# Rescheduling of MoE tiles, row scatters, final combines and PE filler matmuls in the attention and MoE block

A Trainium2 kernel in raw Bass, reviewed for correctness before it was run.

## The reference

~~~python
import numpy as np
import jax
import jax.numpy as jnp
def _softmax(x, axis=-1):
    return jax.nn.softmax(x, axis=axis)
def _gelu(x):
    return jax.nn.gelu(x, approximate=True)
def _silu(x):
    return jax.nn.silu(x)
def _sigmoid(x):
    return jax.nn.sigmoid(x)
def _layernorm(x, axis=-1, eps=1e-05):
    m = jnp.mean(x, axis=axis, keepdims=True)
    v = jnp.var(x, axis=axis, keepdims=True)
    return (x - m) / jnp.sqrt(v + eps)
def _scatter_add(tgt, idx, src, axis=0):
    return tgt.at[idx].add(src)
def _segment_sum(src, seg, n):
    return jax.ops.segment_sum(src, seg, n)
kernel_name = 'mk_prb_d1_jaxref_r8_d2275f'
def setup_inputs(seed: int=0):
    np.random.seed(seed)
    _w = jnp.asarray
    def _L0_attn_setup():
        import jax, jax.numpy as jnp
        import numpy as np
        B, S, E, H = (2, 256, 128, 8)
        DH = E // H
        F = DH // 2
        key = jax.random.key(seed)
        ks = jax.random.split(key, 7)
        sc = E ** (-0.5)
        return {'x': jax.random.normal(ks[0], (B, S, E), dtype=jnp.float32), 'Wq': jax.random.normal(ks[1], (E, E), dtype=jnp.float32) * sc, 'Wk': jax.random.normal(ks[2], (E, E), dtype=jnp.float32) * sc, 'Wv': jax.random.normal(ks[3], (E, E), dtype=jnp.float32) * sc, 'norm_w': jnp.ones((H, DH), dtype=jnp.float32), 'Wo': jax.random.normal(ks[4], (E, E), dtype=jnp.float32) * sc, 'bo': jnp.zeros((E,), dtype=jnp.float32), 'diff_weight': jnp.float32(0.2)}
    _L0_attn_in = _L0_attn_setup()
    def _L0_ffn_setup():
        import jax, jax.numpy as jnp
        import numpy as np
        D_MODEL, FF_DIM = (128, 256)
        N_SHARED, N_ROUTED, TOP_K = (1, 8, 2)
        BATCH, SEQ = (2, 256)
        key = jax.random.key(seed)
        ks = jax.random.split(key, 8)
        init = lambda k, shape: jax.random.normal(k, shape, jnp.float32) * 0.02
        x = jax.random.normal(ks[0], (BATCH, SEQ, D_MODEL), jnp.float32)
        Wg = init(ks[1], (D_MODEL, N_ROUTED))
        Ws1 = init(ks[2], (D_MODEL, FF_DIM))
        Ws3 = init(ks[3], (D_MODEL, FF_DIM))
        Ws2 = init(ks[4], (FF_DIM, D_MODEL))
        We1 = init(ks[5], (N_ROUTED, D_MODEL, FF_DIM))
        We3 = init(ks[6], (N_ROUTED, D_MODEL, FF_DIM))
        We2 = init(ks[7], (N_ROUTED, FF_DIM, D_MODEL))
        return {'x': x, 'Wg': Wg, 'Ws1': Ws1, 'Ws3': Ws3, 'Ws2': Ws2, 'We1': We1, 'We3': We3, 'We2': We2}
    _L0_ffn_in = _L0_ffn_setup()
    _d = {'L0_attn_x': _L0_attn_in['x'], 'L0_attn_Wq': _L0_attn_in['Wq'], 'L0_attn_Wk': _L0_attn_in['Wk'], 'L0_attn_Wv': _L0_attn_in['Wv'], 'L0_attn_norm_w': _L0_attn_in['norm_w'], 'L0_attn_Wo': _L0_attn_in['Wo'], 'L0_attn_bo': _L0_attn_in['bo'], 'L0_attn_diff_weight': _L0_attn_in['diff_weight'], 'L0_ffn_Wg': _L0_ffn_in['Wg'], 'L0_ffn_Ws1': _L0_ffn_in['Ws1'], 'L0_ffn_Ws3': _L0_ffn_in['Ws3'], 'L0_ffn_Ws2': _L0_ffn_in['Ws2'], 'L0_ffn_We1': _L0_ffn_in['We1'], 'L0_ffn_We3': _L0_ffn_in['We3'], 'L0_ffn_We2': _L0_ffn_in['We2']}
    _x0 = _d['L0_attn_x']
    _d['L0_attn_x'] = jax.random.normal(jax.random.fold_in(jax.random.key(seed), 1), (8, 512, 128), dtype=_x0.dtype)
    del _x0
    return _d
def reference(L0_attn_x, L0_attn_Wq, L0_attn_Wk, L0_attn_Wv, L0_attn_norm_w, L0_attn_Wo, L0_attn_bo, L0_attn_diff_weight, L0_ffn_Wg, L0_ffn_Ws1, L0_ffn_Ws3, L0_ffn_Ws2, L0_ffn_We1, L0_ffn_We3, L0_ffn_We2):
    def _L0_attn_ref(x, Wq, Wk, Wv, norm_w, Wo, bo, diff_weight):
        import jax, jax.numpy as jnp
        import numpy as np
        B, S, E, H = (2, 256, 128, 8)
        DH = E // H
        F = DH // 2
        b, s, e = x.shape
        qs = (x @ Wq.T).reshape(b, s, H, 2, F)
        ks_ = (x @ Wk.T).reshape(b, s, H, 2, F)
        vs = (x @ Wv.T).reshape(b, s, H, DH)
        scale = F ** (-0.5)
        scores = jnp.einsum('bqhif,bkhif->ibhqk', qs, ks_) * scale
        atts = jax.nn.softmax(scores, axis=-1)
        att = atts[0] - diff_weight * atts[1]
        o = jnp.einsum('bhqk,bkhe->bqhe', att, vs)
        eps = jnp.finfo(o.dtype).eps
        rms = jax.lax.rsqrt(jnp.mean(o * o, axis=(-2, -1), keepdims=True) + eps)
        normed = (o * rms * norm_w).reshape(b, s, e)
        return (normed @ Wo.T + bo) * (1.0 - diff_weight)
    def _L0_ffn_ref(x, Wg, Ws1, Ws3, Ws2, We1, We3, We2):
        import jax, jax.numpy as jnp
        import numpy as np
        D_MODEL, FF_DIM = (128, 256)
        N_SHARED, N_ROUTED, TOP_K = (1, 8, 2)
        BATCH, SEQ = (2, 256)
        B, S, d = x.shape
        E = Wg.shape[1]
        xf = x.reshape(-1, d)
        T = xf.shape[0]
        gates = jax.nn.sigmoid(xf @ Wg)
        vals, idx = jax.lax.top_k(gates, TOP_K)
        vals = vals / vals.sum(axis=-1, keepdims=True)
        w = jnp.zeros((T, E), x.dtype).at[jnp.arange(T)[:, None], idx].add(vals)
        shared = jax.nn.silu(xf @ Ws1) * (xf @ Ws3) @ Ws2
        h = jax.nn.silu(jnp.einsum('td,edf->tef', xf, We1)) * jnp.einsum('td,edf->tef', xf, We3)
        routed = jnp.einsum('tef,efd,te->td', h, We2, w)
        out = (shared + routed) / (N_SHARED + TOP_K)
        return out.reshape(B, S, d)
    x = L0_attn_x
    xn = _layernorm(x, axis=-1)
    x = x + _L0_attn_ref(xn, L0_attn_Wq, L0_attn_Wk, L0_attn_Wv, L0_attn_norm_w, L0_attn_Wo, L0_attn_bo, L0_attn_diff_weight) + _L0_ffn_ref(xn, L0_ffn_Wg, L0_ffn_Ws1, L0_ffn_Ws3, L0_ffn_Ws2, L0_ffn_We1, L0_ffn_We3, L0_ffn_We2)
    return x
_drawn_inputs = setup_inputs
def setup_inputs(seed=0):
    import zlib
    import numpy as np
    out = dict(_drawn_inputs(seed))
    spreads = {'L0_attn_norm_w': (1.0, 0.2), 'L0_attn_bo': (0.0, 0.1)}
    factors = {'L0_ffn_Wg': 8.0,
     'L0_ffn_Ws1': 8.0,
     'L0_ffn_Ws3': 8.0,
     'L0_ffn_Ws2': 8.0,
     'L0_ffn_We1': 8.0,
     'L0_ffn_We3': 8.0,
     'L0_ffn_We2': 8.0}
    for name, (base, spread) in spreads.items():
        noise = np.random.default_rng([zlib.crc32(name.encode()), seed]).standard_normal(out[name].shape)
        drawn = base * np.exp(spread * noise) if base else spread * noise
        out[name] = jnp.asarray(drawn.astype(out[name].dtype))
    for name, factor in factors.items():
        out[name] = (out[name] * factor).astype(out[name].dtype)
    return out
~~~

## The kernel before

This version passed the check below.

Parts that the change does not touch are left out, as marked.

~~~python
import concourse.bass as bass
from concourse import mybir
from contextlib import ExitStack
def differential_attention_moe_block(
    nc: bass.Bass,
    x_in: bass.AP,
    wqkv: bass.AP,
    wo: bass.AP,
    norm_w: bass.AP,
    bo: bass.AP,
    diff_weight: bass.AP,
    wgate: bass.AP,
    wexp: bass.AP,
    out: bass.AP,
):
    f32 = mybir.dt.float32
    f32r = mybir.dt.float32r
    bf16 = mybir.dt.bfloat16
    i32 = mybir.dt.int32
    ALU = mybir.AluOpType
    ACT = mybir.ActivationFunctionType
    AX = mybir.AxisListType.X
    BATCH, SEQ, D = x_in.shape
    P = 128
    H, DH, MAPS = 8, 16, 2
    FD = DH // MAPS
    HM = H * MAPS
    E = wgate.shape[1]
    FF = 256
    FC = FF // P
    TOPK, SHARED = 2, 1
    QT = SEQ // P
    NT = BATCH * QT
    PARTS, BAND, BANDS = 2, 32, 4
    STEP = PARTS * PARTS
    COLS = HM // BANDS
    HC = COLS // 2
    GROUPS = HM // 4
    QUADS = GROUPS * QT
    SLOTS = BATCH * QUADS
    SCALE = float(FD) ** -0.5
    LN_EPS, RMS_EPS = 1e-5, 2.0 ** -23
    VW, NP = 32, 12
    TOK = 256
    SH_TILES = BATCH * SEQ // TOK
    PIECES = BATCH * SEQ * TOPK // P + E
    RT_TILES = PIECES * P // TOK
    TILES = SH_TILES + RT_TILES
    ROWS = RT_TILES * TOK
    CMAX = BATCH * SEQ // P
    NW = 3
    POST = 7
    LEAD = 11
    RT_AT = [38 + 2 * r for r in range(RT_TILES)]
    SH_AT = [0, 2] + list(range(8, 36, 2))
    TILE_AT = sorted(SH_AT + RT_AT)
    LOAD_Y0 = RT_AT[-1] + 5
    COMBINE_AT = [SLOTS - LEAD + b for b in range(BATCH)]
    NORM_AT = [None, None] + [x - 13 for x in range(2, BATCH)]
    Z_AT = [-7, -3]
    PREFIX_AT = 4
    SCAT0 = 9
    FILLS, FILL_ROWS, FILL_EARLY = 12, 6, 6
    RING4 = 4 * (SLOTS - LEAD)
    W = D + 1
    NX = 4
    q_places, k_places = ((0, 1), (2, 3)), ((0, 2), (1, 3))
    TOKENS = BATCH * SEQ
    xs = nc.dram_tensor("xs", (ROWS, W), f32, kind="Internal").ap()
    yt = nc.dram_tensor("yt", (TOPK * TOKENS + P, D), f32, kind="Internal").ap()
    def tile_at(slot):
        return TILE_AT.index(slot) if slot in TILE_AT else None
    def routed(j):
        return RT_AT.index(TILE_AT[j]) if j is not None and TILE_AT[j] in RT_AT else None
    def shared(j):
        return SH_AT.index(TILE_AT[j]) if j is not None and TILE_AT[j] in SH_AT else None
    def tile_of(r):
        return TILE_AT.index(RT_AT[r])
    def weigh_at(slot):
        even = slot + 2 - slot % 2
        if slot % 2 == 0 or even >= SLOTS or tile_at(even) is not None:
            return even, 1
        return (even, 3) if even % 4 == 0 else (even + 1, 1)
    def rest(slot):
        return 3 if slot >= 0 and slot % 2 == 0 else 1
    def norm_at(slot):
        return NORM_AT.index(slot) if slot in NORM_AT else None
    ctx = ExitStack()
    with ctx:
        def sb(name, shape, dt=f32):
            return ctx.enter_context(nc.sbuf_tensor(name, shape, dt))
        def pb(name):
            return ctx.enter_context(nc.psum_tensor(name, [P, SEQ], f32))
        def sem(name):
            return ctx.enter_context(nc.semaphore(name))
        ident = sb("ident", [P, P])
        ident_b = sb("ident_b", [P, P], bf16)
        tri = sb("tri", [P, P])
        ones_w = sb("ones_w", [P, P])
# ... lines 100 to 111 left out
        wrt = [wrt_all[:, i * 3 * FF:(i + 1) * 3 * FF] for i in range(2 * NW)]
        base = sb("base", [P, NT, D])
        xn = sb("xn", [P, NT, W])
        xT = sb("xT", [P, BATCH, SEQ])
        stats = sb("stats", [P, NT, 6])
        mv = sb("mv", [P, NT, 2])
        ve = sb("ve", [P, NT])
        rstd = sb("rstd", [P, NT])
        nbias = sb("nbias", [P, NT])
        qparts = sb("qparts", [P, PARTS, SEQ], f32r)
        kparts = sb("kparts", [P, PARTS, SEQ], f32r)
# ... lines 123 to 144 left out
        def scratch(at, blocks):
            return wrt_all[:, at * NT * E:(at + blocks) * NT * E].rearrange("p (i e) -> p i e", e=E)
        eg, gate, hot1, hot2 = [scratch(i, 1) for i in range(4)]
        scan = [scratch(6, 2), scratch(4, 2)]
        pre = scratch(8, 1)
        cand = sb("cand", [P, NT, E])
        hot = sb("hot", [P, NT, E])
        rank = sb("rank", [P, E])
        tops = sb("tops", [P, 8, NT])
        wts = sb("wts", [P, TOPK, NT])
        step128 = sb("step128", [P, CMAX])
        cnt = sb("cnt", [P, E, CMAX])
# ... lines 157 to 161 left out
        jidx = sb("jidx", [1, PIECES], i32)
        slot_i = sb("slot_i", [P, TOPK, NT], i32)
        def y_rows(b):
            if b < BATCH // 2:
                at = TOPK * SEQ * b
                flat = xn[:, :, :].rearrange("p i d -> p (i d)")[:, at:at + TOPK * SEQ]
                return flat.rearrange("p (k t d) -> p k t d", k=TOPK, d=D)
            op = (qop[0] if b < BATCH - 2 else kop[0])[:, b % 2 * TOPK:b % 2 * TOPK + TOPK, :]
            return op.bitcast(f32).rearrange("p k (t d) -> p k t d", d=D)
        gbuf = [y_rows(b) for b in range(BATCH)]
        S = [pb(f"S{i}") for i in range(2)]
        ST = [pb(f"ST{i}") for i in range(2)]
        O = pb("O")
        F = [pb(f"F{i}") for i in range(3)]
        def st_bank(n):
            return ST[n % 2] if n < RING4 or n % 4 < 2 else S[n % 2]
        def s_bank(n):
            return S[n % 2] if n >= 4 * LEAD else (S[0], S[1], ST[0], ST[1], O)[n % 5]
        s_x = [sem(f"x_loaded{b}") for b in range(BATCH)]
        s_wqkv, s_small, s_wsh = sem("wqkv_loaded"), sem("small_loaded"), sem("wsh_loaded")
        s_id, s_idb, s_const, s_half, s_wo = sem("ident_set"), sem("ident_b_set"), sem("const_steps"), sem("half_set"), sem("wo_scaled")
        s_ones, s_v0, s_tri = sem("ones_set"), sem("v_set"), sem("tri_set")
        s_pz, s_fill, s_rset = sem("zero_rows_set"), sem("xs_filled"), sem("route_consts")
        s_ln, s_rstd, s_nb, s_xn, s_bias = sem("ln_steps"), sem("rstd_ready"), sem("nbias_ready"), sem("xn_ready"), sem("bias_added")
        s_xT, s_xTc, s_z, s_eg = sem("xT_ready"), sem("xT_copied"), sem("z_ready"), sem("gate_exp")
        s_wg0, s_zc, s_zt = sem("wg_zeroed"), sem("z_copied"), sem("z_turned")
        s_rt, s_pre, s_pc, s_sc = sem("route_steps"), sem("prefix_ready"), sem("prefix_copied"), sem("xs_scattered")
        s_q, s_k, s_v = sem("q_ready"), sem("k_ready"), sem("v_ready")
        s_q1, s_k1, s_qr, s_kr, s_vc = sem("q_hi"), sem("k_hi"), sem("q_lo"), sem("k_lo"), sem("v_copied")
        s_qf, s_kf = sem("q_full"), sem("k_full")
        s_lay = [sem("op_half0"), sem("op_half1")]
        s_s, s_mx, s_ms, s_mT, s_mc = sem("s_ready"), sem("max_done"), sem("max_parts"), sem("mT_ready"), sem("m_copied")
        s_ml = [sem("m_rows0"), sem("m_rows1")]
        s_st, s_p, s_av, s_oe = sem("st_ready"), sem("probs_ready"), sem("av_done"), sem("O_copied")
        s_ot, s_oc, s_inv, s_un = sem("oT_ready"), sem("o_all_ready"), sem("o_inv_ready"), sem("unpack_steps")
        s_ss, s_rms, s_nT, s_nc, s_pj, s_pd = sem("ss_steps"), sem("rms_ready"), sem("nT_ready"), sem("nT_copied"), sem("proj_ready"), sem("proj_added")
        s_wl = [sem(f"w_loaded{i}") for i in range(NW)]
        s_xl = [sem(f"xs_loaded{i}") for i in range(NX)]
        s_xt, s_xtc = sem("xsT_ready"), sem("xsT_copied")
        s_h1, s_h3, s_th, s_u, s_hid = sem("h1_ready"), sem("h3_ready"), sem("tanh_ready"), sem("u_ready"), sem("hid_ready")
        s_y, s_ysh, s_yc = sem("y_ready"), sem("shared_added"), sem("y_copied")
        s_ids = sem("row_ids_set")
        s_ys = [sem(f"y_scattered{i}") for i in range(2)]
        s_g = [sem(f"gathered{b}") for b in range(BATCH)]
        s_cmb, s_out = sem("combine_steps"), sem("out_stored")
        block = ctx.enter_context(nc.Block())
        LN_A = 9
        R_HOT, R_IDX, R_LOAD, R_STEPS = 14, 33, 36, 41
        R_DVE = {n: n for n in range(14)} | {19: 24, 20: 25} | {n: n + 3 for n in range(29, 41)}
        R_POOL = {n: 4 if n < 19 else 6 for n in (14, 15, 16, 17, 18, 21, 22, 23, 24, 25, 26, 27, 28)}
# ... lines 212 to 216 left out
        def _(sp):
# ... lines 218 to 237 left out
                if n >= 2:
                    sp.wait_ge(s_st, 32 * (n - 1))
                for a in range(PARTS):
                    src = a * BANDS * HC
                    sp.dma_start(mop[a::BAND, HC * hf:HC * hf + HC, :].bitcast(f32),
                                 mrows[n % 2][src:src + BANDS * HC, :]).then_inc(s_ml[hf], 16)
            def load_tile(r):
                if r == 0:
                    sp.wait_ge(s_rt, R_LOAD)
                if r >= NW:
                    sp.wait_ge(s_y, tile_of(r - NW) + 1)
                for i in range(2):
                    e = sp.value_load(jidx[0:1, 2 * r + i:2 * r + i + 1], min_val=0, max_val=E - 1)
                    sp.dma_start(wrt[2 * (r % NW) + i][:, :], wexp[bass.ds(e, 1), :, :].rearrange("e p f -> (e p) f")).then_inc(s_wl[r % NW], 16)
                if r == 0:
                    sp.wait_ge(s_sc, 16 * TOPK * NT)
                if r >= NX:
                    sp.wait_ge(s_ys[1], 16 * (r - NX + 1))
                sp.dma_start(xst[r % NX][:, :, :], xs[TOK * r:TOK * r + TOK, :].rearrange("(s p) d -> p s d", p=P)).then_inc(s_xl[r % NX], 16)
            def load_y(b):
                if b == 0:
                    sp.wait_ge(s_ys[1], 16 * RT_TILES)
                if b == BATCH // 2:
                    sp.wait_ge(s_s, 4 * QUADS * (BATCH - 1))
                    sp.wait_ge(s_st, 4 * QUADS * (BATCH - 1))
                for k in range(TOPK):
                    at = TOKENS * k + SEQ * b
                    sp.dma_start(gbuf[b][:, k, :, :], yt[at:at + SEQ, :].rearrange("(t p) d -> p t d", p=P)).then_inc(s_g[b], 16)
            def store_out(n):
                sp.wait_ge(s_cmb, 8 * (n + 1))
                sp.dma_start(out[n].rearrange("(t p) d -> p t d", p=P), base[:, QT * n:QT * n + QT, :]).then_inc(s_out, 16)
# ... lines 269 to 297 left out
            for slot in range(-LEAD, SLOTS + POST):
# ... lines 299 to 304 left out
                    lay_half(1, 0)
                if s == 13 and 2 <= b + 2 < BATCH:
                    if b >= 0:
                        sp.wait_ge(s_st, 4 * (QUADS * b + 8))
                    lay_half(b + 2, 0)
                if s == 7 and 0 <= b < BATCH:
                    lay_m(2 * b + 1)
                if s == 15 and 0 <= b + 1 < BATCH:
                    lay_m(2 * (b + 1))
                if 0 <= slot < FILLS - FILL_EARLY:
                    sp.wait_ge(s_st, 4 * slot + 1)
                    fill(FILL_EARLY + slot)
                r = routed(tile_at(slot + 3))
                if r is not None:
                    load_tile(r)
                if LOAD_Y0 <= slot < LOAD_Y0 + BATCH:
                    load_y(slot - LOAD_Y0)
                if slot - 1 in COMBINE_AT[:-1]:
                    store_out(COMBINE_AT.index(slot - 1))
            for h in range(2):
                store_last(h)
            sp.wait_ge(s_out, 16 * (BATCH + 1))
        def over(col, width):
            return col.unsqueeze(2).to_broadcast([col.shape[0], col.shape[1], width])
        @block.gpsimd
        def _(gp):
            G = nc.gpsimd
            G.memset(half[:, :], -0.5).then_inc(s_half, 1)
            G.memset(ident[:, :], 0.0).then_inc(s_id, 1)
            G.memset(ident_b[:, :], 0.0).then_inc(s_idb, 1)
            gp.wait_ge(s_id, 1)
            G.affine_select(out=ident[:, :], in_=ident[:, :], compare_op=ALU.not_equal, fill=1.0, base=0,
                            pattern=[[-1, P]], channel_multiplier=1).then_inc(s_id, 1)
            gp.wait_ge(s_idb, 1)
            G.affine_select(out=ident_b[:, :], in_=ident_b[:, :], compare_op=ALU.not_equal, fill=1.0, base=0,
                            pattern=[[-1, P]], channel_multiplier=1).then_inc(s_idb, 1)
            gp.wait_ge(s_half, 1)
# ... lines 342 to 365 left out
                gp.wait_ge(s_un, 3 * n + 1)
                G.tensor_tensor(o_sc[n % 2][:, :, :, :], o_all[n % 2][:, :, :, 0:DH],
                                o_inv[n % 2][:, :, :].unsqueeze(3).to_broadcast([P, QT, 4, DH]), ALU.mult).then_inc(s_un, 1)
                gp.wait_ge(s_un, 3 * n + 2)
                if g == 0 and b >= 2:
                    gp.wait_ge(s_nT, b - 1)
                    gp.wait_ge(s_ss, (QT + 1) * (b - 1))
                both = o_sc[n % 2][:, :, :, :].rearrange("p t (h i) e -> p t h i e", i=MAPS)
                G.tensor_tensor(o_n[b % 2][:, :, 2 * DH * g:2 * DH * (g + 1)].rearrange("p t (h e) -> p t h e", h=2),
                                both[:, :, :, 0, :], both[:, :, :, 1, :], ALU.add).then_inc(s_un, 1)
            def rms_pow(b):
                gp.wait_ge(s_ss, (QT + 1) * (b + 1))
                G.tensor_tensor(o_ss[:, 2, :], o_ss[:, 1, :], half[:, :], ALU.pow).then_inc(s_rms, 1)
            def row_ids(k):
                if k:
                    gp.wait_ge(s_sc, 16 * NT * k)
                G.iota(xn[:, :, D:W].bitcast(i32), pattern=[[P, NT], [0, 1]], base=TOKENS * k, channel_multiplier=1).then_inc(s_ids, 1)
            def scatter(n):
                k, i = n // NT, n % NT
                if n == 0:
                    gp.wait_ge(s_fill, 16 * FILLS)
                    gp.wait_ge(s_rt, R_IDX)
                    gp.wait_ge(s_xn, NT)
                if i == 0:
                    row_ids(k)
                    gp.wait_ge(s_ids, k + 2)
                G.indirect_dma_start(xs[:, :], bass.IndirectOffsetOnAxis(ap=slot_i[:, k, i:i + 1], axis=0),
                                     xn[:, i, :], None).then_inc(s_sc, 16)
            def scatter_y(r, i):
                if i == 0:
                    gp.wait_ge(s_yc, r + 1)
                    gp.wait_ge(s_xl[r % NX], 16 * (r // NX + 1))
                    if r:
                        gp.wait_ge(s_ys[1], 16 * r)
                else:
                    gp.wait_ge(s_ys[0], 16 * (r + 1))
                G.indirect_dma_start(yt[:, :], bass.IndirectOffsetOnAxis(ap=xst[r % NX][:, i, D:W].bitcast(i32), axis=0),
                                     ysb[r % 2][:, i, :], None).then_inc(s_ys[i], 16)
            def route(n):
                gp.wait_ge(s_rt, n)
                if n == 14:
                    gp.wait_ge(s_pc, 1)
                if 14 <= n < 19:
                    a, c, d = scan[(n - 14) % 2], scan[(n - 13) % 2], 1 << (n - 14)
                    G.tensor_tensor(c[:, NT:2 * NT, :], a[:, NT:2 * NT, :], a[:, NT - d:2 * NT - d, :], ALU.add).then_inc(s_rt, 1)
                if 21 <= n < 24:
                    a, c, d = ecnt[(n - 21) % 2], ecnt[(n - 20) % 2], 1 << (n - 21)
# ... lines 413 to 415 left out
                if n == 25:
                    G.tensor_tensor(cand[:, :, :], scan[1][:, NT - 1:2 * NT - 1, :],
                                    ebase[:, :].unsqueeze(1).to_broadcast([P, NT, E]), ALU.add).then_inc(s_rt, 1)
                if n == 26:
                    G.tensor_tensor(cand[:, :, :], pre[:, :, :], cand[:, :, :], ALU.add).then_inc(s_rt, 1)
# ... lines 421 to 438 left out
            G.memset(xst[0][:, 0, 0:D], 0.0).then_inc(s_pz, 1)
            G.iota(xst[0][:, 0, D:W].bitcast(i32), pattern=[[0, 1]], base=TOPK * TOKENS, channel_multiplier=1).then_inc(s_ids, 1)
            G.iota(step128[:, :], pattern=[[P, CMAX]], base=0, channel_multiplier=0,
                   allow_small_or_imprecise_dtypes=True).then_inc(s_rset, 1)
            G.iota(jrow[:, :], pattern=[[1, PIECES]], base=0, channel_multiplier=0,
                   allow_small_or_imprecise_dtypes=True).then_inc(s_rset, 1)
            for i in range(2):
                G.memset(scan[i][:, 0:NT, :], 0.0).then_inc(s_rset, 1)
                G.memset(ecnt[i][:, 0:E], 0.0).then_inc(s_rset, 1)
            constants()
# ... lines 449 to 452 left out
            for slot in range(-LEAD, SLOTS + POST):
                b, s = slot // QUADS, slot % QUADS
                x = slot + LEAD - 2
                if 0 <= x < BATCH:
                    add_bias(x)
                if s == 2 and 1 <= b < BATCH:
                    unpack(b - 1, 3)
                if s == (5 if b < BATCH else 3) and 1 <= b:
                    rms_pow(b - 1)
                if s in (6, 10, 14) and 0 <= b < BATCH:
                    unpack(b, (s - 6) // 4)
                for n in range(R_STEPS):
                    if R_POOL.get(n) == slot:
                        route(n)
                if slot >= SCAT0:
                    for i in range(2 + slot % 2):
                        if scat < TOPK * NT:
                            gp.wait_ge(s_mx, 4 * (slot + LEAD) + 1 + i)
                            scatter(scat)
                            scat += 1
                for i in (1, 0):
                    r = routed(tile_at(slot - 3 - i))
                    if r is not None:
                        scatter_y(r, i)
        @block.scalar
        def _(act):
            A = nc.scalar.activation
            def normalise(b):
                act.wait_ge(s_nb, b + 1 if b < 2 else b // 2 + 2)
                for i in range(QT * b, QT * b + QT):
                    A(xn[:, i, 0:D], base[:, i, :], ACT.Identity, bias=nbias[:, i:i + 1], scale=rstd[:, i:i + 1]).then_inc(s_xn, 1)
            def copy_xT(b):
                act.wait_ge(s_xT, b + 1)
# ... lines 486 to 561 left out
            def copy_prefix():
                act.wait_ge(s_pre, 1)
                act.wait_ge(s_rset, 6)
                A(wrt_all[:, 7 * NT * E:9 * NT * E], F[0][:, :], ACT.Copy).then_inc(s_pc, 1)
            normalise(0)
            copy_xT(0)
# ... lines 568 to 624 left out
        def _(dve):
            V = nc.vector
# ... lines 627 to 652 left out
            def route(n):
# ... lines 654 to 667 left out
                if n in (4, 10):
                    V.tensor_tensor(cand[:, :, :], cand[:, :, :], rank[:, :].unsqueeze(1).to_broadcast([P, NT, E]), ALU.mult).then_inc(s_rt, 1)
                if n == 6:
                    V.tensor_tensor(hot1[:, :, :], cand[:, :, :], over(rank1, E), ALU.is_equal).then_inc(s_rt, 1)
# ... lines 672 to 688 left out
                if n == 37:
                    V.tensor_scalar(total, total, 2.0 * (SHARED + TOPK), None, ALU.mult).then_inc(s_rt, 1)
                if n == 38:
                    V.reciprocal(inv, total).then_inc(s_rt, 1)
# ... lines 693 to 716 left out
            def row_max(slot, k):
# ... lines 718 to 720 left out
                if slot % 8 == 0 and k == 0 and slot >= 16:
                    dve.wait_ge(s_ms, 3 * (slot // 8 - 1))
                V.reduce_max(rowmax[hf][:, (k + 2) % BANDS, q // QT % HC, q % QT:q % QT + 1], s_bank(n)[:, :], AX).then_inc(s_mx, 1)
            def max_parts(n, i):
                hf = n % 2
                m = rowmax[hf][:, :, :, :].rearrange("p j c t -> p t j c")
                if i == 0:
                    dve.wait_ge(s_mx, 32 * (n + 1))
                    if n >= 2:
                        dve.wait_ge(s_mT, n - 1)
# ... lines 731 to 784 left out
            def add_proj(b):
# ... lines 786 to 790 left out
                for t in range(QT):
                    row = base[:, QT * b + t, :]
                    V.scalar_tensor_tensor(out=row, in0=F[1][:, t * P:(t + 1) * P], scalar=o_ss[:, 2, t:t + 1], in1=row,
                                           op0=ALU.mult, op1=ALU.add).then_inc(s_pd, 1)
            def combine(b):
                dve.wait_ge(s_g[b], 16 * TOPK)
                dve.wait_ge(s_rt, R_STEPS)
                dve.wait_ge(s_ysh, 2 * (b + 1))
                if b < BATCH - 1:
                    dve.wait_ge(s_pd, QT * (b + 1))
                for k in range(TOPK):
                    for t in range(QT):
                        if k:
# ... lines 804 to 823 left out
            for slot in range(-LEAD, SLOTS + POST):
                b, s = slot // QUADS, slot % QUADS
                j = tile_at(slot - 2)
                i = shared(j)
                if i is not None:
                    add_shared(j, i)
                j = tile_at(slot - 1)
                if j is not None:
                    gate_u(j)
                for k in range(4):
                    if slot + LEAD < SLOTS:
                        row_max(slot + LEAD, k)
                    for n in range(R_STEPS):
                        if R_DVE.get(n) == 4 * slot + k:
                            route(n)
                    if j is not None and k == 1:
                        gate_hid(j)
                    at = slot + LEAD - (1 if slot >= 0 else 0)
                    n = at // 8 - 1
                    if at % 8 == 0 and 0 <= n < 2 * BATCH and k == (1 if slot >= 0 else 0):
                        for i in range(3):
                            max_parts(n, i)
                    if k == 1:
                        if s == 4 and 1 <= b < BATCH:
                            squares(b - 1)
                        if s == 8 and 1 <= b < BATCH:
                            add_proj(b - 1)
                        if slot == -LEAD:
                            ln_bias(5, 6, 8)
                        if slot == -8:
                            residue_q(1)
                            residue_k(1)
                        if s == 10 and 2 <= b + 2 < BATCH:
                            residue_q(b + 2)
                        if s == 12 and 2 <= b + 2 < BATCH:
                            residue_k(b + 2)
                    if k == 3:
                        if s == 1 and b >= 1:
                            inverse(b - 1, 3)
                        if s == 1 and b == BATCH:
                            unpack_last()
                        if s in (5, 9, 13) and 0 <= b < BATCH:
                            inverse(b, (s - 5) // 4)
                        if s == 2 and b == BATCH:
                            squares(b - 1)
                        if s == 4 and b == BATCH:
                            add_proj(b - 1)
                        if slot in COMBINE_AT:
                            combine(COMBINE_AT.index(slot))
        @block.tensor
        def _(pe):
            mm, tr = nc.tensor.matmul, nc.tensor.transpose
            free = [None, None, None]
            END = SLOTS + 1
            def claim(f, s_done, value):
                if free[f] is not None:
                    pe.wait_ge(*free[f])
                free[f] = (s_done, value)
                return F[f]
            def keep_busy(n):
                for _ in range(n):
                    mm(O[:, 0:P], ident_b[:, :], ident_b[:, :], start=True, stop=True)
            def do_xT(b):
                bank = ST[1] if b == 1 else claim(0, s_xTc, b + 1)
                pe.wait_ge(s_xn, QT * (b + 1))
                for t in range(QT):
                    last = tr(bank[:, t * P:(t + 1) * P], xn[:, QT * b + t, 0:D], ident[:, :])
                last.then_inc(s_xT, 1)
            def do_q(b):
                bank = claim(1, s_qr, 1) if b == 0 else claim(1 if b == 1 else 2, s_qf, b)
                pe.wait_ge(s_xTc, b + 1)
                mm(bank[:, :], wqkvT[:, 0, :], xT[:, b, :], start=True, stop=True).then_inc(s_q, 1)
            def do_k(b):
                bank = claim(2, s_kr, 1) if b == 0 else claim(2, s_kf, b)
                mm(bank[:, :], wqkvT[:, 1, :], xT[:, b, :], start=True, stop=True).then_inc(s_k, 1)
            def do_v(b):
                bank = claim(0 if b == 0 else 2, s_vc, b + 1)
                for t in range(QT):
                    last = mm(bank[:, t * P:(t + 1) * P], xT[:, b, t * P:(t + 1) * P], wqkvT[:, 2, :], start=True, stop=True)
                last.then_inc(s_v, 1)
            def do_z(g):
                bank = claim(1, s_zc, g + 1)
                pe.wait_ge(s_xTc, 4 * (g + 1))
                for j in range(4):
                    last = mm(bank[VW * j:VW * (j + 1), :], wg[:, :], xT[:, 4 * g + j, :], start=True, stop=True, tile_position=(0, VW * j))
                last.then_inc(s_z, 1)
            def turn_z(g):
# ... lines 911 to 915 left out
            def do_prefix():
                bank = claim(0, s_pc, 1)
                pe.wait_ge(s_tri, 3)
                pe.wait_ge(s_rt, R_HOT)
                h = hot[:, :, :].rearrange("p i e -> p (i e)")
                mm(bank[:, 0:NT * E], ones_w[:, :], h, start=True, stop=True)
                mm(bank[:, NT * E:2 * NT * E], tri[:, :], h, start=True, stop=True).then_inc(s_pre, 1)
            def do_mT(n):
                bank = claim(2, s_mc, n + 1)
# ... lines 925 to 942 left out
            def do_proj(b):
# ... lines 944 to 947 left out
                for t in range(QT):
                    last = mm(bank[:, t * P:(t + 1) * P], nT[:, t * P:(t + 1) * P], woT[:, :], start=True, stop=True)
                last.then_inc(s_pj, 1)
            def score_max(slot, k):
                n = 4 * slot + k
                b, q, hf = slot // QUADS, slot % QUADS, slot // 8 % 2
                if slot % 8 == 0 and k == 0:
                    pe.wait_ge(s_lay[hf], 16 * 8 * (b + 1))
                if n >= 4 * LEAD + 2:
                    pe.wait_ge(s_mx, n - 1)
                elif n >= 4 * LEAD:
                    pe.wait_ge(s_mx, n - 3)
                elif n >= 5:
                    pe.wait_ge(s_mx, n - 4)
                c, t, at = q // QT, q % QT, (k + 2) % BANDS * BAND
                mm(s_bank(n)[:, :], qop[b % 2][at:at + BAND, c, t * P:(t + 1) * P], kop[b % 2][at:at + BAND, c, :],
                   start=True, stop=True, tile_position=(at, 0)).then_inc(s_s, 1)
            def score_exp(slot, k):
                n = 4 * slot + k
# ... lines 967 to 973 left out
                elif n >= RING4 + 2:
                    pe.wait_ge(s_mx, 4 * SLOTS)
                elif n >= 2:
                    pe.wait_ge(s_p, n - 1)
                else:
                    pe.wait_ge(s_mx, 4 * LEAD - 1 + n)
                c, t, at = q // QT, q % QT, k * BAND
                mm(st_bank(n)[:, :], kop[b % 2][at:at + BAND, c, t * P:(t + 1) * P], qop[b % 2][at:at + BAND, c, :],
                   start=True, stop=False, tile_position=(at, 0))
            def subtract_max(slot, k):
                n, c, at = 4 * slot + k, slot % QUADS // QT, k * BAND
                mm(st_bank(n)[:, :], ones_r[at:at + PARTS, :], mop[at:at + PARTS, c, :],
                   start=False, stop=True, tile_position=(at, 0)).then_inc(s_st, 1)
            def weigh(slot):
                b, g, t = slot // QUADS, slot % QUADS // QT, slot % QT
# ... lines 989 to 1001 left out
            def tokens(j):
                r, i = routed(j), shared(j)
                if r is None:
                    return xT[:, i // 2, i % 2 * TOK:i % 2 * TOK + TOK]
                return xsT[r % 2][:, :]
# ... lines 1007 to 1012 left out
            def up(j, side):
                bank = claim(side, (s_u, s_hid)[side], j + 1)
                if side == 0:
                    if j == 0:
                        pe.wait_ge(s_wsh, 16)
                    r = routed(j)
                    if r is None:
                        pe.wait_ge(s_xTc, shared(j) // 2 + 1)
                    else:
                        pe.wait_ge(s_wl[r % NW], 32 * (r // NW + 1))
                        pe.wait_ge(s_xtc, r + 1)
                for c in range(FC):
                    at = side * FF + c * P
                    if routed(j) is None:
                        last = mm(bank[:, c * TOK:(c + 1) * TOK], wsh[:, at:at + P], tokens(j), start=True, stop=True)
                    else:
                        for i in range(2):
                            last = mm(bank[:, c * TOK + i * P:c * TOK + (i + 1) * P], weights(j, i)[:, at:at + P],
                                      tokens(j)[:, i * P:(i + 1) * P], start=True, stop=True)
                last.then_inc((s_h1, s_h3)[side], 1)
            def down(j):
                r = routed(j)
                if r is None:
                    bank = claim(2, s_ysh, shared(j) + 1)
                else:
                    bank = claim(2, s_yc, r + 1)
                pe.wait_ge(s_hid, j + 1)
                for i in range(2):
                    for c in range(FC):
                        last = mm(bank[:, i * P:(i + 1) * P], hid[j % 2][:, c, i * P:(i + 1) * P],
                                  weights(j, i)[:, 2 * FF + c * P:2 * FF + (c + 1) * P], start=(c == 0), stop=(c == FC - 1))
                last.then_inc(s_y, 1)
# ... lines 1045 to 1059 left out
                    do_k(b + 2)
                if s == 12 and 1 <= b + 1 < BATCH:
                    do_v(b + 1)
            pe.wait_ge(s_idb, 2)
            keep_busy(115)
            pe.wait_ge(s_id, 2)
            do_xT(0)
            pe.wait_ge(s_wqkv, 16)
            do_q(0)
            do_k(0)
            do_xT(1)
            do_q(1)
            do_k(1)
            do_v(0)
            pe.wait_ge(s_small, 16 * 5)
            for slot in range(-LEAD, SLOTS + POST):
                b, s = slot // QUADS, slot % QUADS
                for k in range(4):
                    if slot < 0 and k == 0:
                        for i in range(4):
                            score_max(slot + LEAD, i)
                    if slot >= 0 and k % 2 == 1:
                        for i in (k - 1, k):
                            if slot < SLOTS:
                                score_exp(slot, i)
                        for i in (k - 1, k):
                            if slot + LEAD < SLOTS:
                                score_max(slot + LEAD, i)
                        for i in (k - 1, k):
                            if slot < SLOTS:
                                subtract_max(slot, i)
                    for i in (slot - 2, slot - 1):
                        if 0 <= i < SLOTS and weigh_at(i) == (slot, k):
                            weigh(i)
                    if k == 1:
                        if s == (8 if b < BATCH else 4) and b >= 1:
                            do_proj(b - 1)
                        if slot == PREFIX_AT:
                            do_prefix()
                    j = tile_at(slot)
                    if j is not None and k == 3:
                        up(j, 0)
                    j = tile_at(slot - 1)
                    if j is not None and k == 1:
                        up(j, 1)
                    if k == rest(slot):
                        x = norm_at(slot - 2)
                        if x is not None:
                            do_xT(x)
                        other(slot)
                        if slot == END:
                            keep_busy(28)
                        if slot == END + 2:
                            keep_busy(10)
                    if k == 3:
                        if slot in Z_AT:
                            do_z(Z_AT.index(slot))
                        if slot - 1 in Z_AT:
                            turn_z(Z_AT.index(slot - 1))
                        r = routed(tile_at(slot + 1))
                        if r is not None:
                            do_xsT(r)
                        j = tile_at(slot - 1)
                        if j is not None:
                            down(j)
def kernel(**inputs):
    import numpy as np
    import concourse.bacc as bacc
    from concourse.bass_utils import run_bass_kernel_spmd
    x = np.ascontiguousarray(inputs['L0_attn_x'])
    order = [0] * 128
    for h in range(8):
        for i in range(2):
            for f in range(8):
                order[h // 4 * 64 + ((h % 2 * 2 + i) * 8 + f) * 2 + h // 2 % 2] = h * 16 + i * 8 + f
# ... lines 1135 to 1146 left out
    for name, value in laid.items():
        a = np.ascontiguousarray(value)
        arrays[f"in_{name}"] = a
        args.append(nc.dram_tensor(f"in_{name}", a.shape, mybir.dt.from_np(a.dtype), kind="ExternalInput").ap())
    args.append(nc.dram_tensor("out_x", x.shape, mybir.dt.float32, kind="ExternalOutput").ap())
# ... lines 1152 to 1155 left out
~~~

## The change

The change spreads the work more evenly over the slots. Routed tiles start later, three shared-expert tiles move behind them, and the combines run directly after the y rows are loaded. The row scatters are limited to two in flight by giving each parity its own semaphore. Extra filler matmuls on O and on free F banks keep the tensor engine's clock up in the start phase and the tail.

~~~diff
--- before.py
+++ after.py
@@ -50,13 +50,13 @@
     CMAX = BATCH * SEQ // P
     NW = 3
     POST = 7
     LEAD = 11
-    RT_AT = [38 + 2 * r for r in range(RT_TILES)]
-    SH_AT = [0, 2] + list(range(8, 36, 2))
+    RT_AT = [44 + 2 * r for r in range(RT_TILES)]
+    SH_AT = [0, 2, 8, 10, 12, 14, 18, 20, 24, 26, 30, 34, 38, 116, 120, 124]
     TILE_AT = sorted(SH_AT + RT_AT)
     LOAD_Y0 = RT_AT[-1] + 5
-    COMBINE_AT = [SLOTS - LEAD + b for b in range(BATCH)]
+    COMBINE_AT = [LOAD_Y0 + 2 + b for b in range(BATCH - 1)] + [SLOTS - 1]
     NORM_AT = [None, None] + [x - 13 for x in range(2, BATCH)]
     Z_AT = [-7, -3]
     PREFIX_AT = 4
     SCAT0 = 9
@@ -184,9 +184,9 @@
         s_pz, s_fill, s_rset = sem("zero_rows_set"), sem("xs_filled"), sem("route_consts")
         s_ln, s_rstd, s_nb, s_xn, s_bias = sem("ln_steps"), sem("rstd_ready"), sem("nbias_ready"), sem("xn_ready"), sem("bias_added")
         s_xT, s_xTc, s_z, s_eg = sem("xT_ready"), sem("xT_copied"), sem("z_ready"), sem("gate_exp")
         s_wg0, s_zc, s_zt = sem("wg_zeroed"), sem("z_copied"), sem("z_turned")
-        s_rt, s_pre, s_pc, s_sc = sem("route_steps"), sem("prefix_ready"), sem("prefix_copied"), sem("xs_scattered")
+        s_rt, s_pre, s_pc, s_sc = sem("route_steps"), sem("prefix_ready"), sem("prefix_copied"), [sem(f"xs_scattered{i}") for i in range(2)]
         s_q, s_k, s_v = sem("q_ready"), sem("k_ready"), sem("v_ready")
         s_q1, s_k1, s_qr, s_kr, s_vc = sem("q_hi"), sem("k_hi"), sem("q_lo"), sem("k_lo"), sem("v_copied")
         s_qf, s_kf = sem("q_full"), sem("k_full")
         s_lay = [sem("op_half0"), sem("op_half1")]
@@ -249,9 +249,10 @@
                 for i in range(2):
                     e = sp.value_load(jidx[0:1, 2 * r + i:2 * r + i + 1], min_val=0, max_val=E - 1)
                     sp.dma_start(wrt[2 * (r % NW) + i][:, :], wexp[bass.ds(e, 1), :, :].rearrange("e p f -> (e p) f")).then_inc(s_wl[r % NW], 16)
                 if r == 0:
-                    sp.wait_ge(s_sc, 16 * TOPK * NT)
+                    for i in range(2):
+                        sp.wait_ge(s_sc[i], 16 * TOPK * NT // 2)
                 if r >= NX:
                     sp.wait_ge(s_ys[1], 16 * (r - NX + 1))
                 sp.dma_start(xst[r % NX][:, :, :], xs[TOK * r:TOK * r + TOK, :].rearrange("(s p) d -> p s d", p=P)).then_inc(s_xl[r % NX], 16)
             def load_y(b):
@@ -316,11 +317,12 @@
                     fill(FILL_EARLY + slot)
                 r = routed(tile_at(slot + 3))
                 if r is not None:
                     load_tile(r)
-                if LOAD_Y0 <= slot < LOAD_Y0 + BATCH:
-                    load_y(slot - LOAD_Y0)
-                if slot - 1 in COMBINE_AT[:-1]:
+                if LOAD_Y0 <= slot < LOAD_Y0 + BATCH // 2:
+                    load_y(2 * (slot - LOAD_Y0))
+                    load_y(2 * (slot - LOAD_Y0) + 1)
+                if slot - 1 in COMBINE_AT:
                     store_out(COMBINE_AT.index(slot - 1))
             for h in range(2):
                 store_last(h)
             sp.wait_ge(s_out, 16 * (BATCH + 1))
@@ -377,9 +379,10 @@
                 gp.wait_ge(s_ss, (QT + 1) * (b + 1))
                 G.tensor_tensor(o_ss[:, 2, :], o_ss[:, 1, :], half[:, :], ALU.pow).then_inc(s_rms, 1)
             def row_ids(k):
                 if k:
-                    gp.wait_ge(s_sc, 16 * NT * k)
+                    for i in range(2):
+                        gp.wait_ge(s_sc[i], 16 * NT // 2 * k)
                 G.iota(xn[:, :, D:W].bitcast(i32), pattern=[[P, NT], [0, 1]], base=TOKENS * k, channel_multiplier=1).then_inc(s_ids, 1)
             def scatter(n):
                 k, i = n // NT, n % NT
                 if n == 0:
@@ -388,10 +391,12 @@
                     gp.wait_ge(s_xn, NT)
                 if i == 0:
                     row_ids(k)
                     gp.wait_ge(s_ids, k + 2)
+                if n >= 2:
+                    gp.wait_ge(s_sc[n % 2], 16 * (n // 2))
                 G.indirect_dma_start(xs[:, :], bass.IndirectOffsetOnAxis(ap=slot_i[:, k, i:i + 1], axis=0),
-                                     xn[:, i, :], None).then_inc(s_sc, 16)
+                                     xn[:, i, :], None).then_inc(s_sc[n % 2], 16)
             def scatter_y(r, i):
                 if i == 0:
                     gp.wait_ge(s_yc, r + 1)
                     gp.wait_ge(s_xl[r % NX], 16 * (r // NX + 1))
@@ -464,11 +469,11 @@
                 for n in range(R_STEPS):
                     if R_POOL.get(n) == slot:
                         route(n)
                 if slot >= SCAT0:
-                    for i in range(2 + slot % 2):
+                    for i in range(2):
                         if scat < TOPK * NT:
-                            gp.wait_ge(s_mx, 4 * (slot + LEAD) + 1 + i)
+                            gp.wait_ge(s_mx, 4 * (slot + LEAD) + 1 + 2 * i)
                             scatter(scat)
                             scat += 1
                 for i in (1, 0):
                     r = routed(tile_at(slot - 3 - i))
@@ -867,10 +872,11 @@
                         if s == 2 and b == BATCH:
                             squares(b - 1)
                         if s == 4 and b == BATCH:
                             add_proj(b - 1)
-                        if slot in COMBINE_AT:
-                            combine(COMBINE_AT.index(slot))
+                        for i in range(BATCH):
+                            if COMBINE_AT[i] == slot:
+                                combine(i)
         @block.tensor
         def _(pe):
             mm, tr = nc.tensor.matmul, nc.tensor.transpose
             free = [None, None, None]
@@ -879,11 +885,13 @@
                 if free[f] is not None:
                     pe.wait_ge(*free[f])
                 free[f] = (s_done, value)
                 return F[f]
-            def keep_busy(n):
+            def keep_busy(n, f=None):
+                if f is not None and free[f] is not None:
+                    pe.wait_ge(*free[f])
                 for _ in range(n):
-                    mm(O[:, 0:P], ident_b[:, :], ident_b[:, :], start=True, stop=True)
+                    mm((O if f is None else F[f])[:, 0:P], ident_b[:, :], ident_b[:, :], start=True, stop=True)
             def do_xT(b):
                 bank = ST[1] if b == 1 else claim(0, s_xTc, b + 1)
                 pe.wait_ge(s_xn, QT * (b + 1))
                 for t in range(QT):
@@ -1071,8 +1079,9 @@
             do_q(1)
             do_k(1)
             do_v(0)
             pe.wait_ge(s_small, 16 * 5)
+            keep_busy(40)
             for slot in range(-LEAD, SLOTS + POST):
                 b, s = slot // QUADS, slot % QUADS
                 for k in range(4):
                     if slot < 0 and k == 0:
@@ -1087,8 +1096,10 @@
                                 score_max(slot + LEAD, i)
                         for i in (k - 1, k):
                             if slot < SLOTS:
                                 subtract_max(slot, i)
+                    if k == 1 and RT_AT[-1] < slot < SLOTS and slot % 4 in (2, 3):
+                        keep_busy(6, 0)
                     for i in (slot - 2, slot - 1):
                         if 0 <= i < SLOTS and weigh_at(i) == (slot, k):
                             weigh(i)
                     if k == 1:
@@ -1106,8 +1117,10 @@
                         x = norm_at(slot - 2)
                         if x is not None:
                             do_xT(x)
                         other(slot)
+                        if slot == -1:
+                            keep_busy(28, 2)
                         if slot == END:
                             keep_busy(28)
                         if slot == END + 2:
                             keep_busy(10)
@@ -1115,8 +1128,10 @@
                         if slot in Z_AT:
                             do_z(Z_AT.index(slot))
                         if slot - 1 in Z_AT:
                             turn_z(Z_AT.index(slot - 1))
+                        if RT_AT[-1] < slot < SLOTS and slot % 4 in (2, 3):
+                            keep_busy(6, 0)
                         r = routed(tile_at(slot + 1))
                         if r is not None:
                             do_xsT(r)
                         j = tile_at(slot - 1)
~~~

## The check

The check is the build for the chip, then a run in the instruction-level simulator with its race detector on. The run must end, and the outputs must be finite and agree with the reference within bounds. The ways it can end:

A. it passes
B. a data race: two accesses to the same memory (SBUF, PSUM or DRAM) that nothing orders, a PSUM bank conflict among them
C. a semaphore race: a wait that different increments can meet, or an increment or clear that is not ordered with a wait and can change what the wait sees
D. deadlock or hang: instructions wait on each other for ever, whether the build finds the cycle, the simulator stops, or the run times out
E. NaN or inf turns up in an output or on the way
F. wrong values: finite, but they differ from the reference by more than the check allows
G. a read of memory that was never written or still holds another tile's data, or an access out of bounds
H. the build refuses the kernel: no space, an operand or instruction that the hardware rules do not allow, or a check of the builder such as low-precision accumulation
I. the chip stops the program with an error

## The review, before the run

**Tile table.** `SH_AT` has 16 entries and `RT_AT` runs over 44..114, with no shared slot. Routed tiles are now j = 13..48 and shared tiles 13..15 are j = 49..51. The visible users go through `routed(j)`, `shared(j)` and `tile_of(r)`: `up`, `down`, the `s_y` wait in `load_tile`, and `scatter_y`. None assumes that all shared tiles come first. Token reads `xT[:, i // 2, ...]` now reach slot 125. In the shown code only `xn`, `qop[0]` and `kop[0]` are reused for y rows, not `xT`.

**Shared adds against combines.** DVE adds shared tile i at `SH_AT[i] + 2`. Tile 13 is added at 118, before `add_proj(6)` at 120 and `combine(6)` at 127. Tiles 14 and 15 are added at 122 and 126, before `combine(7)` at 127. `combine` waits on `s_ysh >= 2 * (b + 1)`, and `s_pd >= 28` for b = 6 is met at slot 120.

**Combine and store.** `COMBINE_AT` is 121..127 followed by a second 127. The DVE loop `for i in range(BATCH)` issues `combine(6)` then `combine(7)`. On SP, `COMBINE_AT.index(127)` is 6, so slot 128 stores batch 6 and `store_last` takes batch 7. That gives 7 + 2 stores against `16 * (BATCH + 1)`.

**y loads.** Slots 119..122 load batches 0..7 in pairs, each on its own `s_g[b]`. The last `scatter_y` is at slot 118, and `load_y(0)` waits for `s_ys[1] >= 576`. `lay_m(15)` runs earlier in slot 119, so it is not stuck behind that wait. The `qop`/`kop` reuse keeps its 448 waits on `s_s` and `s_st`.

**Scatters.** There are 64 scatters, 32 per semaphore, 512 each; SP waits for 512 on both. Scatter n waits for `16 * (n // 2)`, exactly everything issued on that parity, so no other increments can satisfy it. `row_ids(1)` waits for 256 on each, the first 32 scatters. Two per slot from 9 ends at 40, before `load_tile(0)` at SP slot 41. The new `s_mx` wait points at `row_max` k = 2 of the same slot, which needs nothing later from gpsimd.

**Filler matmuls.** `keep_busy(n, f)` waits on `free[f]` and leaves it set, so the next `claim` waits on the same completion. All writers are PE, nobody reads the junk, and no accumulation group is open in those banks. `keep_busy(40)` writes O before the first score uses it.

**Filler deadlock.** Slot 115, k = 1 waits for `s_u >= 49`, meaning `gate_u(48)` at the head of DVE slot 115, which in turn needs ACT's tanh. In every earlier routed slot, `score_max` k = 2 needs a `row_max` behind `gate_u`, and `subtract_max` k = 2 follows it on PE. So tanh must already precede the exp of k = 2. The k = 0, 1 `subtract_max` calls are issued before the filler, so the wait can end. Slots 118/119, 122/123 and 126/127 wait for `s_u` 50, 51 and 52, produced in DVE slots 117, 121 and 125. DVE slot 125 comes behind combines 0..3, which need only DMAs already free to run.

**Weigh placement.** Slots without a tile move `weigh_at` to (4m, 3) or (4m+3, 1). Both patterns existed before, for example 111 → (112, 3) and 109 → (111, 1). Weigh 117 at (119, 1) and 119 at (120, 1) keep slot order.

**F[2] in the tail.** `down(49)` at (117, 3) sets `free[2]` to `s_ysh` 14. A later claim waits for the DVE add at 118, as in the early shared region.

**Least trusted place.** The fillers on F[0] at k = 3 of even slots run directly after `other(slot)`. If an unseen step there claimed F[0] and its ACT copy sat behind the next slot's exp, PE would hang. Apart from those of `up(j, 0)`, the visible claims in that region use F[1] and F[2], and tile-free slots were chosen. The filler on F[2] at slot -1 needs only copies of earlier PE work.

A 82%, B 4%, C 2%, D 7%, E 0.5%, F 2%, G 1%, H 1%, I 0.5%

Forecast: A

## The result

The version passed the check. It also gave the right result on a Trainium2 chip.

## An earlier try

An earlier version of this change failed with a semaphore race:

~~~text
SemaphoreRace: Pool (I-1625) waits for semaphore $137 xs_scattered >= 16, which can be met by Pool (I-1611) (incremented it to 16) and also by Pool (I-1615) (incremented it to 32): on hardware the wait may pass after either.
~~~

From that version to this one:

~~~diff
--- before.py
+++ after.py
@@ -179,19 +179,19 @@
             return S[n % 2] if n >= 4 * LEAD else (S[0], S[1], ST[0], ST[1], O)[n % 5]
         s_x = [sem(f"x_loaded{b}") for b in range(BATCH)]
         s_wqkv, s_small, s_wsh = sem("wqkv_loaded"), sem("small_loaded"), sem("wsh_loaded")
         s_id, s_idb, s_const, s_half, s_wo = sem("ident_set"), sem("ident_b_set"), sem("const_steps"), sem("half_set"), sem("wo_scaled")
         s_ones, s_v0, s_tri = sem("ones_set"), sem("v_set"), sem("tri_set")
         s_pz, s_fill, s_rset = sem("zero_rows_set"), sem("xs_filled"), sem("route_consts")
         s_ln, s_rstd, s_nb, s_xn, s_bias = sem("ln_steps"), sem("rstd_ready"), sem("nbias_ready"), sem("xn_ready"), sem("bias_added")
         s_xT, s_xTc, s_z, s_eg = sem("xT_ready"), sem("xT_copied"), sem("z_ready"), sem("gate_exp")
         s_wg0, s_zc, s_zt = sem("wg_zeroed"), sem("z_copied"), sem("z_turned")
-        s_rt, s_pre, s_pc, s_sc = sem("route_steps"), sem("prefix_ready"), sem("prefix_copied"), sem("xs_scattered")
+        s_rt, s_pre, s_pc, s_sc = sem("route_steps"), sem("prefix_ready"), sem("prefix_copied"), [sem(f"xs_scattered{i}") for i in range(2)]
         s_q, s_k, s_v = sem("q_ready"), sem("k_ready"), sem("v_ready")
         s_q1, s_k1, s_qr, s_kr, s_vc = sem("q_hi"), sem("k_hi"), sem("q_lo"), sem("k_lo"), sem("v_copied")
         s_qf, s_kf = sem("q_full"), sem("k_full")
         s_lay = [sem("op_half0"), sem("op_half1")]
         s_s, s_mx, s_ms, s_mT, s_mc = sem("s_ready"), sem("max_done"), sem("max_parts"), sem("mT_ready"), sem("m_copied")
         s_ml = [sem("m_rows0"), sem("m_rows1")]
         s_st, s_p, s_av, s_oe = sem("st_ready"), sem("probs_ready"), sem("av_done"), sem("O_copied")
         s_ot, s_oc, s_inv, s_un = sem("oT_ready"), sem("o_all_ready"), sem("o_inv_ready"), sem("unpack_steps")
         s_ss, s_rms, s_nT, s_nc, s_pj, s_pd = sem("ss_steps"), sem("rms_ready"), sem("nT_ready"), sem("nT_copied"), sem("proj_ready"), sem("proj_added")
@@ -244,19 +244,20 @@
             def load_tile(r):
                 if r == 0:
                     sp.wait_ge(s_rt, R_LOAD)
                 if r >= NW:
                     sp.wait_ge(s_y, tile_of(r - NW) + 1)
                 for i in range(2):
                     e = sp.value_load(jidx[0:1, 2 * r + i:2 * r + i + 1], min_val=0, max_val=E - 1)
                     sp.dma_start(wrt[2 * (r % NW) + i][:, :], wexp[bass.ds(e, 1), :, :].rearrange("e p f -> (e p) f")).then_inc(s_wl[r % NW], 16)
                 if r == 0:
-                    sp.wait_ge(s_sc, 16 * TOPK * NT)
+                    for i in range(2):
+                        sp.wait_ge(s_sc[i], 16 * TOPK * NT // 2)
                 if r >= NX:
                     sp.wait_ge(s_ys[1], 16 * (r - NX + 1))
                 sp.dma_start(xst[r % NX][:, :, :], xs[TOK * r:TOK * r + TOK, :].rearrange("(s p) d -> p s d", p=P)).then_inc(s_xl[r % NX], 16)
             def load_y(b):
                 if b == 0:
                     sp.wait_ge(s_ys[1], 16 * RT_TILES)
                 if b == BATCH // 2:
                     sp.wait_ge(s_s, 4 * QUADS * (BATCH - 1))
                     sp.wait_ge(s_st, 4 * QUADS * (BATCH - 1))
@@ -373,33 +374,34 @@
                     gp.wait_ge(s_ss, (QT + 1) * (b - 1))
                 both = o_sc[n % 2][:, :, :, :].rearrange("p t (h i) e -> p t h i e", i=MAPS)
                 G.tensor_tensor(o_n[b % 2][:, :, 2 * DH * g:2 * DH * (g + 1)].rearrange("p t (h e) -> p t h e", h=2),
                                 both[:, :, :, 0, :], both[:, :, :, 1, :], ALU.add).then_inc(s_un, 1)
             def rms_pow(b):
                 gp.wait_ge(s_ss, (QT + 1) * (b + 1))
                 G.tensor_tensor(o_ss[:, 2, :], o_ss[:, 1, :], half[:, :], ALU.pow).then_inc(s_rms, 1)
             def row_ids(k):
                 if k:
-                    gp.wait_ge(s_sc, 16 * NT * k)
+                    for i in range(2):
+                        gp.wait_ge(s_sc[i], 16 * NT // 2 * k)
                 G.iota(xn[:, :, D:W].bitcast(i32), pattern=[[P, NT], [0, 1]], base=TOKENS * k, channel_multiplier=1).then_inc(s_ids, 1)
             def scatter(n):
                 k, i = n // NT, n % NT
                 if n == 0:
                     gp.wait_ge(s_fill, 16 * FILLS)
                     gp.wait_ge(s_rt, R_IDX)
                     gp.wait_ge(s_xn, NT)
                 if i == 0:
                     row_ids(k)
                     gp.wait_ge(s_ids, k + 2)
                 if n >= 2:
-                    gp.wait_ge(s_sc, 16 * (n - 1))
+                    gp.wait_ge(s_sc[n % 2], 16 * (n // 2))
                 G.indirect_dma_start(xs[:, :], bass.IndirectOffsetOnAxis(ap=slot_i[:, k, i:i + 1], axis=0),
-                                     xn[:, i, :], None).then_inc(s_sc, 16)
+                                     xn[:, i, :], None).then_inc(s_sc[n % 2], 16)
             def scatter_y(r, i):
                 if i == 0:
                     gp.wait_ge(s_yc, r + 1)
                     gp.wait_ge(s_xl[r % NX], 16 * (r // NX + 1))
                     if r:
                         gp.wait_ge(s_ys[1], 16 * r)
                 else:
                     gp.wait_ge(s_ys[0], 16 * (r + 1))
                 G.indirect_dma_start(yt[:, :], bass.IndirectOffsetOnAxis(ap=xst[r % NX][:, i, D:W].bitcast(i32), axis=0),
~~~

## Why

The version passed, and most of the review's points can be closed by the printed lines that order each place. The earlier try decides one of them. The rest is code reading.

**Scatters on GpSimd.** This is the place that did fail once. The earlier version kept one semaphore and waited `gp.wait_ge(s_sc, 16 * (n - 1))`. The value 16 in the message belongs to n = 2. By then scatters 0 and 1 had been issued, so 32 increments were on their way and a wait for 16 could be met by either scatter. The Trainium skill's "DMA: Bandwidth & Descriptors" says why this is real: each of the 16 DMA engines posts its own +1, so two DMAs in flight on one semaphore can fill a count together before the first has landed.

The passing version waits `gp.wait_ge(s_sc[n % 2], 16 * (n // 2))`. Before scatter n, exactly n // 2 scatters of that parity have been issued, so the wait asks for all of them and no other mix can meet it. The totals agree elsewhere. `row_ids(1)` needs `16 * NT // 2 * k` = 256 per parity, which is the first 32 scatters. `load_tile(0)` needs 512 per parity, which is all 64. Waiting on only the even parity in `row_ids` would let the iota overwrite row ids that a scatter of the other parity may still be reading (not run).

**Tile numbers.** Thirteen shared tiles now precede the routed ones, where there were sixteen. `load_tile` waits on `tile_of(r - NW) + 1`, and `tile_of` looks the index up, so r = 3 waits for `s_y >= 14`, which is routed tile 0. A fixed offset of 16 would have asked for 17, which is routed tile 3 itself, still unloaded (not run).

**Two combines in one slot.** `COMBINE_AT` holds 127 twice. The new DVE loop `for i in range(BATCH)` issues batches 6 and 7. The former `combine(COMBINE_AT.index(slot))` would have found only index 6 and left batch 7 uncombined (not run). On SP the `index` lookup is right: it stores batch 6 in slot 128, and `store_last` follows.

**Shared adds.** Tiles 13, 14 and 15 are added in DVE slots 118, 122 and 126. Combines 6 and 7 run in slot 127 and need `s_ysh` 14 and 16.

**Fillers in F banks.** `keep_busy(n, f)` first does `pe.wait_ge(*free[f])`, the same completion that the next `claim` waits for. In PE slot 115, k = 1, that is `s_u >= 49`. Without the wait the fillers would overwrite columns 0 to 127 of F[0] while tile 48's first product may still be read (not run).

The wait ends. In PE order both `subtract_max` calls for k = 0 and 1 come before the filler. On DVE, `gate_u` stands at the head of its slot, ahead of that slot's `row_max` calls. The later fillers need `s_u` 50, 51 and 52 from DVE slots 117, 121 and 125. The last stands behind combines 0 to 3, which need y loads but, as far as the printed lines show, nothing that PE issues behind the fillers of slots 126 and 127. Between the visible matmul groups no accumulation is open in the bank, so the bits cleared by `start=True` cost nothing.

**What is not settled.** `other`, `gate_u`, `add_shared`, part of `weigh` and most of the ACT stream are left out above. That they fit the new order rests on the pass. Apart from the earlier try, which lacked only the split of `s_sc`, no run above left out a single part of the passing version.

## On a chip

On silicon each of 16 engines posts its own increment (DMA page); here the version also gave the right result on a chip. Whether the fillers keep the tensor engine's clock up, or the new schedule is faster, is shown by nothing printed above.

## The review in hindsight

The forecast was right. The step with a tool message behind it is the count in the scatter paragraph: "Scatter n waits for `16 * (n // 2)`, exactly everything issued on that parity". The earlier try failed on just the point that this count closes.

The filler argument was also sound and went beyond the visible lines. It inferred where tanh must stand on ACT from a wait chain that already held in every earlier routed slot: `score_max` k = 2 behind a `row_max` behind `gate_u`. It then checked that the `subtract_max` calls for k = 0 and 1 come before the filler.

The place named as least trusted, an unseen step in `other(slot)`, could not be settled from the printed code. Putting the largest share of the remaining doubt on a hang there was reasonable. The doubled 127 in `COMBINE_AT` was traced on both engines. No real flaw stands out.

## What to carry to other kernels

When several DMAs may be in flight, let a wait on their semaphore ask for everything issued on it so far, and give each in-flight slot its own semaphore. A wait for "all but the last one" on a shared semaphore was refused above as a race, and splitting it by parity passed. When one counter is split in two, recount every other wait on it, as `row_ids` and `load_tile` needed here.
